# FFN stage: rounding of h shared between Vector and GpSimd, with the transpose and down-projection pipeline one tile deeper

A Trainium2 kernel in raw Bass, reviewed for correctness before it was run.

## The reference

~~~python
import numpy as np
import jax
import jax.numpy as jnp
def _softmax(x, axis=-1):
    return jax.nn.softmax(x, axis=axis)
def _gelu(x):
    return jax.nn.gelu(x, approximate=True)
def _silu(x):
    return jax.nn.silu(x)
def _sigmoid(x):
    return jax.nn.sigmoid(x)
def _layernorm(x, axis=-1, eps=1e-05):
    m = jnp.mean(x, axis=axis, keepdims=True)
    v = jnp.var(x, axis=axis, keepdims=True)
    return (x - m) / jnp.sqrt(v + eps)
def _scatter_add(tgt, idx, src, axis=0):
    return tgt.at[idx].add(src)
def _segment_sum(src, seg, n):
    return jax.ops.segment_sum(src, seg, n)
kernel_name = 'mk_prb_d1_jaxref_r4_7d77a6'
def setup_inputs(seed: int=0):
    np.random.seed(seed)
    _w = jnp.asarray
    def _L0_attn_setup():
        import jax, jax.numpy as jnp
        import numpy as np
        HEADS = 16
        DIM_HEAD = 64
        ROT_DIM = 32
        SCALE = DIM_HEAD ** (-0.5)
        def _rope(x):
            n = x.shape[2]
            inv_freq = 1.0 / 10000.0 ** (jnp.arange(0, ROT_DIM, 2, dtype=jnp.float32) / ROT_DIM)
            ang = jnp.arange(n, dtype=jnp.float32)[:, None] * inv_freq[None, :]
            cos, sin = (jnp.cos(ang), jnp.sin(ang))
            x_rot, x_pass = (x[..., :ROT_DIM], x[..., ROT_DIM:])
            x1 = x_rot[..., 0::2]
            x2 = x_rot[..., 1::2]
            y1 = x1 * cos - x2 * sin
            y2 = x2 * cos + x1 * sin
            y = jnp.stack([y1, y2], axis=-1).reshape(x_rot.shape)
            return jnp.concatenate([y, x_pass], axis=-1)
        key = jax.random.key(seed)
        ks = jax.random.split(key, 5)
        b, n, d = (4, 512, 256)
        inner = HEADS * DIM_HEAD
        return {'queries': jax.random.normal(ks[0], (b, n, d), jnp.float32), 'Wq': jax.random.normal(ks[1], (d, inner), jnp.float32) * d ** (-0.5), 'Wkv': jax.random.normal(ks[2], (d, 2 * inner), jnp.float32) * d ** (-0.5), 'Wout': jax.random.normal(ks[3], (inner, d), jnp.float32) * inner ** (-0.5), 'bout': jnp.zeros((d,), jnp.float32)}
    _L0_attn_in = _L0_attn_setup()
    def _L0_ffn_setup():
        import jax, jax.numpy as jnp
        import numpy as np
        BLOCK = 16
        _GRID = jnp.array([0.0, 0.5, 1.0, 1.5, 2.0, 3.0, 4.0, 6.0], dtype=jnp.float32)
        _MID = jnp.array([0.25, 0.75, 1.25, 1.75, 2.5, 3.5, 5.0], dtype=jnp.float32)
        def fp4_quant_dequant(x):
            shape = x.shape
            xb = x.reshape(shape[:-1] + (shape[-1] // BLOCK, BLOCK))
            scale = jnp.max(jnp.abs(xb), axis=-1, keepdims=True) / 6.0
            scale = jnp.maximum(scale, jnp.float32(1e-12))
            xn = xb / scale
            idx = jnp.searchsorted(_MID, jnp.abs(xn))
            q = _GRID[idx] * jnp.sign(xn) * scale
            return q.reshape(shape)
        def fp4_linear(x, w):
            xq = fp4_quant_dequant(x)
            wq = fp4_quant_dequant(w)
            return jnp.einsum('bsk,nk->bsn', xq, wq)
        key = jax.random.key(seed)
        k1, k2, k3, k4 = jax.random.split(key, 4)
        H, I = (256, 704)
        x = jax.random.normal(k1, (4, 1024, H), dtype=jnp.float32)
        w_gate = jax.random.normal(k2, (I, H), dtype=jnp.float32) * 0.02
        w_up = jax.random.normal(k3, (I, H), dtype=jnp.float32) * 0.02
        w_down = jax.random.normal(k4, (H, I), dtype=jnp.float32) * 0.02
        return {'x': x, 'w_gate': w_gate, 'w_up': w_up, 'w_down': w_down}
    _L0_ffn_in = _L0_ffn_setup()
    _d = {'L0_attn_queries': _L0_attn_in['queries'], 'L0_attn_Wq': _L0_attn_in['Wq'], 'L0_attn_Wkv': _L0_attn_in['Wkv'], 'L0_attn_Wout': _L0_attn_in['Wout'], 'L0_attn_bout': _L0_attn_in['bout'], 'L0_ffn_w_gate': _L0_ffn_in['w_gate'], 'L0_ffn_w_up': _L0_ffn_in['w_up'], 'L0_ffn_w_down': _L0_ffn_in['w_down']}
    _x0 = _d['L0_attn_queries']
    _d['L0_attn_queries'] = jax.random.normal(jax.random.fold_in(jax.random.key(seed), 1), (4, 1024, 256), dtype=_x0.dtype)
    del _x0
    return _d
def reference(L0_attn_queries, L0_attn_Wq, L0_attn_Wkv, L0_attn_Wout, L0_attn_bout, L0_ffn_w_gate, L0_ffn_w_up, L0_ffn_w_down):
    def _L0_attn_ref(queries, Wq, Wkv, Wout, bout):
        import jax, jax.numpy as jnp
        import numpy as np
        HEADS = 16
        DIM_HEAD = 64
        ROT_DIM = 32
        SCALE = DIM_HEAD ** (-0.5)
        def _rope(x):
            n = x.shape[2]
            inv_freq = 1.0 / 10000.0 ** (jnp.arange(0, ROT_DIM, 2, dtype=jnp.float32) / ROT_DIM)
            ang = jnp.arange(n, dtype=jnp.float32)[:, None] * inv_freq[None, :]
            cos, sin = (jnp.cos(ang), jnp.sin(ang))
            x_rot, x_pass = (x[..., :ROT_DIM], x[..., ROT_DIM:])
            x1 = x_rot[..., 0::2]
            x2 = x_rot[..., 1::2]
            y1 = x1 * cos - x2 * sin
            y2 = x2 * cos + x1 * sin
            y = jnp.stack([y1, y2], axis=-1).reshape(x_rot.shape)
            return jnp.concatenate([y, x_pass], axis=-1)
        b, n, _ = queries.shape
        q = queries @ Wq
        kv = queries @ Wkv
        k, v = jnp.split(kv, 2, axis=-1)
        split_heads = lambda t: t.reshape(b, n, HEADS, DIM_HEAD).transpose(0, 2, 1, 3)
        q, k, v = (split_heads(q), split_heads(k), split_heads(v))
        q, k = (_rope(q), _rope(k))
        sim = jnp.einsum('bhid,bhjd->bhij', q, k) * SCALE
        attn = jax.nn.softmax(sim, axis=-1)
        out = jnp.einsum('bhij,bhjd->bhid', attn, v)
        out = out.transpose(0, 2, 1, 3).reshape(b, n, HEADS * DIM_HEAD)
        return out @ Wout + bout
    def _L0_ffn_ref(x, w_gate, w_up, w_down):
        import jax, jax.numpy as jnp
        import numpy as np
        BLOCK = 16
        _GRID = jnp.array([0.0, 0.5, 1.0, 1.5, 2.0, 3.0, 4.0, 6.0], dtype=jnp.float32)
        _MID = jnp.array([0.25, 0.75, 1.25, 1.75, 2.5, 3.5, 5.0], dtype=jnp.float32)
        def fp4_quant_dequant(x):
            shape = x.shape
            xb = x.reshape(shape[:-1] + (shape[-1] // BLOCK, BLOCK))
            scale = jnp.max(jnp.abs(xb), axis=-1, keepdims=True) / 6.0
            scale = jnp.maximum(scale, jnp.float32(1e-12))
            xn = xb / scale
            idx = jnp.searchsorted(_MID, jnp.abs(xn))
            q = _GRID[idx] * jnp.sign(xn) * scale
            return q.reshape(shape)
        def fp4_linear(x, w):
            xq = fp4_quant_dequant(x)
            wq = fp4_quant_dequant(w)
            return jnp.einsum('bsk,nk->bsn', xq, wq)
        gate = fp4_linear(x, w_gate)
        y = fp4_linear(x, w_up)
        h = jax.nn.silu(gate) * y
        return fp4_linear(h, w_down)
    x = L0_attn_queries
    xn = _layernorm(x, axis=-1)
    x = x + _L0_attn_ref(xn, L0_attn_Wq, L0_attn_Wkv, L0_attn_Wout, L0_attn_bout) + _L0_ffn_ref(xn, L0_ffn_w_gate, L0_ffn_w_up, L0_ffn_w_down)
    return x
_drawn_inputs = setup_inputs
def setup_inputs(seed=0):
    import zlib
    import numpy as np
    out = dict(_drawn_inputs(seed))
    spreads = {'L0_attn_bout': (0.0, 0.1)}
    factors = {}
    for name, (base, spread) in spreads.items():
        noise = np.random.default_rng([zlib.crc32(name.encode()), seed]).standard_normal(out[name].shape)
        drawn = base * np.exp(spread * noise) if base else spread * noise
        out[name] = jnp.asarray(drawn.astype(out[name].dtype))
    for name, factor in factors.items():
        out[name] = (out[name] * factor).astype(out[name].dtype)
    return out
~~~

## The kernel before

This version passed the check below.

Parts that the change does not touch are left out, as marked.

~~~python
from contextlib import ExitStack
import numpy as np
import concourse.bass as bass
from concourse import mybir
F32 = mybir.dt.float32
F32R = mybir.dt.float32r
I32 = mybir.dt.int32
ALU = mybir.AluOpType
ACT = mybir.ActivationFunctionType
AX = mybir.AxisListType
P = 128
BATCH, SEQ, D = 4, 1024, 256
HEADS, DH, ROT = 16, 64, 32
INNER = HEADS * DH
FF = 704
BLOCK16 = 16
TOK = BATCH * SEQ
TILES = TOK // P
DC = D // P
FT = -(-FF // P)
FPAD = FT * P
FH = FF // 2
PAIRS = INNER // P
STEPS = BATCH * PAIRS
QT = SEQ // P
WP = 3 * P
GRP = 4
GCOL = GRP * P
SCALE = DH ** -0.5
EPS = 1e-5
EXPONENT = 0x7F800000
ROUND_AT = 1.5 * 2.0 ** 22
TIE_DOWN = 1.0 + 2.0 ** -21
HI, LO = 0, 1
PARTS = ((HI, HI), (LO, HI), (HI, LO))
class Chain:
    def __init__(self, eng, sem):
        self.eng, self.sem, self.base, self.n = eng, sem, 0, 0
    def turn(self, base):
        self.base, self.n = base, 0
    def mark(self, ins):
        ins.then_inc(self.sem, 1)
        self.n += 1
    def wait(self):
        self.eng.wait_ge(self.sem, self.base + self.n)
    def link(self, ins, beside=None):
        self.mark(ins)
        if beside:
# ... lines 49 to 52 left out
def spread(ap):
    return ap.unsqueeze(2).to_broadcast([P, ap.shape[1], BLOCK16])
def scale_steps(v, src, tmp):
    nb = src.shape[1] // BLOCK16
    amax, scale, inv = (a[:, 0:nb] for a in tmp[0:3])
# ... lines 58 to 62 left out
    ]
def block_scales(nc, chain, src, tmp, beside=()):
    for k, step in enumerate(scale_steps(nc.vector, src, tmp)):
        chain.link(step(), beside[k] if k < len(beside) else None)
def round_steps(v, m_v, src, dst, tmp):
    cols = src.shape[1]
    scale, inv = (a[:, 0:cols // BLOCK16] for a in tmp[1:3])
    y, m = (a[:, 0:cols] for a in tmp[3:5])
    return [
        lambda: v.tensor_tensor(blocks(y), blocks(src), spread(inv), ALU.mult),
        lambda: m_v.tensor_scalar(m.bitcast(I32), y.bitcast(I32), EXPONENT, None, ALU.bitwise_and),
        lambda: m_v.tensor_scalar(m, m, 1.0, ROUND_AT, ALU.max, ALU.mult),
        lambda: v.tensor_tensor(y, y, m, ALU.add),
        lambda: v.tensor_tensor(y, y, m, ALU.subtract),
        lambda: v.tensor_tensor(blocks(dst), blocks(y), spread(scale), ALU.mult),
    ]
def round_blocks(nc, chain, src, dst, tmp, beside=()):
    *steps, last = round_steps(nc.vector, nc.vector, src, dst, tmp)
    for k, step in enumerate(steps):
        chain.link(step(), beside[k] if k < len(beside) else None)
    return last()
SCALE_OPS = 4
ROUND_OPS = 5
X_OPS = SCALE_OPS + 2
QUANT_OPS = SCALE_OPS + ROUND_OPS
def weights_part(nc, sb, psum, sem, io, kept):
    w_in = sb("w_in", [P, 2, FT * D], F32)
    wd_in = sb("wd_in", [P, DC * FPAD], F32)
    wq8 = sb("wq8", [P, 2, FT * D], F32)
    wd8 = sb("wd8", [P, DC * FPAD], F32)
    y = sb("y", [P, FT * D], F32)
    m = sb("m", [P, FT * D], F32)
    amax = sb("amax", [P, FT * D // BLOCK16], F32)
    scale = sb("scale", [P, FT * D // BLOCK16], F32)
    inv = sb("inv", [P, FT * D // BLOCK16], F32)
    tmp = (amax, scale, inv, y, m)
    wp_in = sb("wp_in", [P, 2, DC * WP], F32)
    wp_hl = sb("wp_hl", [P, 2, 2, DC * WP], F32R)
    wo_in = sb("wo_in", [P, PAIRS * D], F32)
    stats = sb("stats", [P, TILES, 6], F32)
# ... lines 103 to 120 left out
    with nc.Block() as block:
        @block.sync
        def _(sp):
            full = FF // P
            for w, name in enumerate(("w_gate", "w_up")):
                rows = w_in[:, w, :].rearrange("p (t k) -> p t k", k=D)
                sp.dma_start(rows[:, 0:full, :],
                             io[name][0:full * P, :].rearrange("(t p) k -> p t k", p=P)).then_inc(w_ff_in[w], 16)
                sp.dma_start(rows[0:FF - full * P, full, :], io[name][full * P:FF, :]).then_inc(w_ff_in[w], 16)
            sp.dma_start(wd_in[:, :].rearrange("p (o k) -> p o k", o=DC)[:, :, 0:FF],
                         io["w_down"].rearrange("(o p) k -> p o k", p=P)).then_inc(w_ff_in[2], 16)
            sp.dma_start(ident[:, :], io["tables"][:, 0:P]).then_inc(tables_in, 16)
            sp.dma_start(x_all[:, :].rearrange("p (t d) -> p t d", d=D),
                         io["x"].rearrange("(t p) d -> p t d", p=P)).then_inc(x_in, 16)
# ... lines 135 to 152 left out
        @block.gpsimd
        def _(pool):
            used, full = FF % P, FF // P
            nc.gpsimd.memset(w_in[used:P, :, full * D:FT * D], 0.0).then_inc(pads, 1)
            pool.wait_ge(pads, 1)
            nc.gpsimd.memset(wd_in[:, :].rearrange("p (o k) -> p o k", o=DC)[:, :, FF:FPAD], 0.0).then_inc(pads, 1)
            for pr in range(PAIRS):
                u = pr % 2
                pool.wait_ge(wp_high, pr + 1)
                nc.gpsimd.tensor_tensor(wp_hl[:, u, LO, :], wp_in[:, u, :], wp_hl[:, u, HI, :].bitcast(F32),
                                        ALU.subtract).then_inc(wp_low, 1)
            pool.wait_ge(wo_high, 1)
            nc.gpsimd.tensor_tensor(wo[:, LO, :], wo_in[:, :], wo[:, HI, :].bitcast(F32), ALU.subtract)
        @block.vector
        def _(dve):
            chain = Chain(dve, chain_s)
            def low_parts(n):
                dve.wait_ge(high_out, n + 1)
                for src, dst in outputs(n, *units[n]):
                    last = nc.vector.tensor_tensor(dst[LO], src, dst[HI].bitcast(F32), ALU.subtract)
                last.then_inc(low_out, 1)
            def statistics(k):
                if k == 0:
                    dve.wait_ge(x_in, 16)
                for t in range(GRP * k, GRP * (k + 1)):
                    nc.vector.bn_stats(stats[:, t, :], x_all[:, t * D:(t + 1) * D]).then_inc(stats_done, 1)
            dve.wait_ge(pads, 2)
            beside = [lambda k=k: statistics(k) for k in range(TILES // GRP)]
            for w in range(2):
                dve.wait_ge(w_ff_in[w], 32)
                block_scales(nc, chain, w_in[:, w, :], tmp)
                round_blocks(nc, chain, w_in[:, w, :], wq8[:, w, :], tmp).then_inc(quantised, 1)
                if w == 1:
                    low_parts(0)
# ... lines 187 to 190 left out
            low_parts(3)
            round_blocks(nc, chain, wd_in[:, :], wd8[:, :], tmp, beside[4:8]).then_inc(quantised, 1)
            dve.wait_ge(tables_in, 48)
            for t in range(1, GRP):
                nc.vector.tensor_copy(kept["bout"][:, t * D:(t + 1) * D], kept["bout"][:, 0:D])
            dve.wait_ge(stats_done, TILES)
            v = nc.vector
            even, odd = stats[:, :, 1], stats[:, :, 4]
# ... lines 199 to 204 left out
            chain.link(v.scalar_tensor_tensor(out=var, in0=spread, scalar=1.0 / D, in1=diff, op0=ALU.mult, op1=ALU.add))
            v.tensor_scalar(var, var, EPS, None, ALU.add).then_inc(var_ready, 1)
            dve.wait_ge(sd_ready, 1)
            chain.link(v.reciprocal(root, root))
# ... lines 209 to 213 left out
        @block.scalar
        def _(act):
            def high_parts(n):
                act.wait_ge(turned, n + 1)
                for src, dst in outputs(n, *units[n]):
                    last = nc.scalar.activation(dst[HI], src, ACT.Copy)
                last.then_inc(high_out, 1)
            def high_pair(pr):
                u = pr % 2
                act.wait_ge(wp_loaded[u], 16 * (pr // 2 + 1))
                if pr >= 2:
                    act.wait_ge(wp_stored[u], 16 * (pr // 2))
                nc.scalar.activation(wp_hl[:, u, HI, :], wp_in[:, u, :], ACT.Copy).then_inc(wp_high, 1)
            for pairs, tiles in (((0, 1), (0, 1)), ((2, 3), (2, 3)), ((4, 5, 6, 7), ())):
                for pr in pairs:
                    high_pair(pr)
                for n in tiles:
                    high_parts(n)
            act.wait_ge(wo_loaded, 16)
            nc.scalar.activation(wo[:, HI, :], wo_in[:, :], ACT.Copy).then_inc(wo_high, 1)
            for n in range(4, len(units)):
                high_parts(n)
            act.wait_ge(var_ready, 1)
            nc.scalar.activation(ln[4][:, :], ln[3][:, :], ACT.Sqrt).then_inc(sd_ready, 1)
        @block.tensor
        def _(pe):
            pe.wait_ge(tables_in, 48)
            for n, (kind, w, c) in enumerate(units):
                pe.wait_ge(quantised, w + 1 if kind == "gu" else 3)
                if n >= 2:
                    pe.wait_ge(low_out, n - 1)
# ... lines 245 to 247 left out
                        last = nc.tensor.transpose(dst[:, t * P:(t + 1) * P],
                                                   wq8[:, w, t * D + c * P:t * D + (c + 1) * P], ident[:, :])
                else:
                    for j in range(c, min(c + 4, FT)):
                        for o in range(DC):
                            at = (j - c) * D + o * P
                            last = nc.tensor.transpose(dst[:, at:at + P],
                                                       wd8[:, o * FPAD + j * P:o * FPAD + (j + 1) * P], ident[:, :])
                last.then_inc(turned, 1)
def ffn_part(nc, sb, psum, sem, io, kept):
    NG = TILES // GRP
    xn = sb("xn", [P, 2, GRP * D], F32)
    xq = sb("xq", [P, 2, GRP * D], F32)
    tmp = tuple(sb(f"f_{name}", [P, GRP * D // n], F32)
                for name, n in (("amax", BLOCK16), ("scale", BLOCK16), ("inv", BLOCK16), ("y", 1), ("m", 1)))
    xtmp = tuple(sb(f"x_{name}", [P, GRP * D // n], F32)
                 for name, n in (("amax", BLOCK16), ("scale", BLOCK16), ("inv", BLOCK16), ("y", 1), ("m", 1)))
    xnT = sb("xnT", [P, GRP, 2, DC, P], F32R)
    xqT = sb("xqT", [P, GRP, 2, DC, P], F32R)
    sg = sb("sg", [P, FF], F32)
    h = sb("h", [P, FF], F32)
    hq = sb("hq", [P, FPAD], F32)
    hT = sb("hT", [P, 2, FT, P], F32R)
    xb = sb("xb", [P, 2, GRP * D], F32)
    res = sb("res", [P, 2, D], F32)
    turn = psum("turn", [P, 2 * 512], F32)
    x_ps = psum("x_ps", [P, 512], F32)
    gate_ps = psum("gate_ps", [P, 2, 512], F32)
    up_ps = psum("up_ps", [P, 2, 512], F32)
    down_ps = psum("down_ps", [P, 512], F32)
    chain_s, pool_chain = sem("f_chain"), sem("f_pool_chain")
    pad_zero, first_ready = sem("pad_zero"), sem("first_ready")
    x_normed, x_steps, y_ready, group_ready = sem("x_normed"), sem("x_steps"), sem("y_ready"), sem("group_ready")
    x_turned, x_high, x_low = sem("x_turned"), sem("x_high"), sem("x_low")
    xn_stored = sem("xn_stored")
    bias_added = sem("bias_added")
    gate_up, silu_done, h_done, hq_ready = sem("gate_up"), sem("silu_done"), sem("h_done"), sem("hq_ready")
    h_turned, h_high, h_low, down_done = sem("h_turned"), sem("h_high"), sem("h_low"), sem("down_done")
    res_ready, res_stored = sem("res_ready"), [sem(f"res_stored{i}") for i in range(2)]
    x_all, mean, rstd, ident = kept["x_all"], kept["mean"], kept["rstd"], kept["ident"]
    wgT, wdT = kept["wgT"], kept["wdT"]
    def groups(eng, group):
        group(0, 0)
        group(1, 1)
        with eng.Fori(1, NG // 2 - 1) as n:
            group(n * 2, 0)
            group(n * 2 + 1, 1)
        group(NG - 2, 0)
        group(NG - 1, 1)
    def ahead(g, k):
        return type(g) is not int or g + k < NG
    def x_parts(t):
        for to, c0 in ((xnT, 0), (xqT, 2 * P)):
            yield to[:, t], x_ps[:, c0:c0 + 2 * P].rearrange("p (c n) -> p c n", c=DC)
    with nc.Block() as block:
        @block.vector
        def _(dve):
            chain = Chain(dve, chain_s)
            def x_step(g, u, k):
                if k == 0:
                    dve.wait_ge(x_normed, g)
                else:
                    dve.wait_ge(x_steps, X_OPS * (g - 1) + k)
                if k == SCALE_OPS:
                    dve.wait_ge(y_ready, g)
                steps = (scale_steps(nc.vector, xn[:, u, :], xtmp)
                         + round_steps(nc.gpsimd, nc.vector, xn[:, u, :], xq[:, u, :], xtmp)[1:3])
                steps[k]().then_inc(x_steps, 1)
            def normalise(g, u, t):
                if t == 0:
                    if not (type(g) is int and g < 2):
                        dve.wait_ge(x_turned, GRP * (g - 1))
                        dve.wait_ge(group_ready, g - 1)
                at = g * GRP + t
                ins = nc.vector.tensor_scalar(
# ... lines 323 to 326 left out
                return ins
            def low_x(n, t, i):
                if i == 0:
                    dve.wait_ge(x_high, n + 1)
                to, src = list(x_parts(t))[i]
                ins = nc.vector.tensor_tensor(to[:, LO], src, to[:, HI].bitcast(F32), ALU.subtract)
                if i == 1:
                    ins.then_inc(x_low, 1)
            def low_h(n):
                dve.wait_ge(h_high, n + 1)
                nc.vector.tensor_tensor(hT[:, LO, :, :], turn[:, 0:FPAD].rearrange("p (c n) -> p c n", c=FT),
                                        hT[:, HI, :, :].bitcast(F32), ALU.subtract).then_inc(h_low, 1)
            def add_rest(g, u, t):
                dve.wait_ge(down_done, g * GRP + t + 1)
                dve.wait_ge(bias_added, g + 1)
                if not (type(g) is int and g * GRP + t < 2):
                    dve.wait_ge(res_stored[t % 2], 16 * (g * 2 + t // 2))
                nc.vector.tensor_tensor(res[:, t % 2, :], down_ps[:, 0:D], xb[:, u, t * D:(t + 1) * D],
                                        ALU.add).then_inc(res_ready, 1)
            def group(g, u):
                chain.turn(first_ops + g * GRP * QUANT_OPS)
                for t in range(GRP):
                    n = g * GRP + t
                    later = []
                    if t == 0 and ahead(g, 2):
                        for tile in range(GRP):
                            normalise(g + 2, u, tile)
                    if t == 0 and ahead(g, 2):
                        later = [lambda k=k: x_step(g + 2, u, k) for k in range(SCALE_OPS)]
                    if t == 2 and ahead(g, 2):
                        later = [lambda k=k: x_step(g + 2, u, k) for k in range(SCALE_OPS, X_OPS)]
                    dve.wait_ge(silu_done, n + 1)
                    nc.vector.tensor_tensor(h[:, :].rearrange("p (a n) -> p a n", a=2),
                                            sg[:, :].rearrange("p (a n) -> p a n", a=2),
                                            up_ps[:, :, 0:FH], ALU.mult).then_inc(h_done, 1)
                    dve.wait_ge(h_done, n + 1)
                    block_scales(nc, chain, h[:, :], tmp, later)
                    if not (type(n) is int and n == 0):
                        low_h(n - 1)
                    x_low_steps = [lambda i=i: low_x(n + GRP, t, i) for i in range(2)] if ahead(g, 1) else []
                    round_blocks(nc, chain, h[:, :], hq[:, 0:FF], tmp,
                                 [None] * 3 + x_low_steps).then_inc(hq_ready, 1)
                    if t:
                        add_rest(g, u, t - 1)
                    elif not (type(g) is int and g == 0):
                        add_rest(g - 1, 1 - u, GRP - 1)
            nc.vector.memset(hq[:, FF:FPAD], 0.0).then_inc(pad_zero, 1)
            for t in range(GRP):
                chain.mark(normalise(0, 0, t))
            chain.wait()
            block_scales(nc, chain, xn[:, 0, :], tmp)
            round_blocks(nc, chain, xn[:, 0, :], xq[:, 0, :], tmp).then_inc(first_ready, 1)
            first_ops = chain.n
            for t in range(GRP):
                normalise(1, 1, t)
            for k in range(X_OPS):
                x_step(1, 1, k)
            for t in range(GRP):
                for i in range(2):
                    low_x(t, t, i)
            groups(dve, group)
            low_h(TILES - 1)
            add_rest(NG - 1, 1, GRP - 1)
        @block.gpsimd
        def _(pool):
            chain = Chain(pool, pool_chain)
            def prepare(g, u):
                chain.turn((g - 1) * 2)
                scaled, _, _, added, rounded, last = round_steps(nc.gpsimd, nc.vector, xn[:, u, :], xq[:, u, :], xtmp)
                pool.wait_ge(x_steps, X_OPS * (g - 1) + SCALE_OPS)
                scaled().then_inc(y_ready, 1)
                pool.wait_ge(x_steps, X_OPS * g)
                chain.link(added())
                chain.link(rounded())
                last().then_inc(group_ready, 1)
            def bias(g, u):
                nc.gpsimd.tensor_tensor(xb[:, u, :], x_all[:, bass.ds(g * GRP * D, GRP * D)], kept["bout"][:, :],
                                        ALU.add).then_inc(bias_added, 1)
            def group(g, u):
                if ahead(g, 1) and not (type(g) is int and g == 0):
                    pool.wait_ge(res_ready, g * GRP)
                if ahead(g, 2):
                    prepare(g + 2, u)
                if ahead(g, 1):
                    bias(g + 1, 1 - u)
            prepare(1, 1)
            bias(0, 0)
            groups(pool, group)
        @block.scalar
        def _(act):
            def high_x(n, t):
                act.wait_ge(x_turned, n + 1)
                if t == 0 and not (type(n) is int and n == 0):
                    act.wait_ge(xn_stored, 4 * n)
                for to, src in x_parts(t):
                    ins = nc.scalar.activation(to[:, HI], src, ACT.Copy)
                ins.then_inc(x_high, 1)
            def silu(n):
                act.wait_ge(gate_up, n + 1)
                if not (type(n) is int and n == 0):
                    act.wait_ge(h_done, n)
                nc.scalar.activation(sg[:, :].rearrange("p (a n) -> p a n", a=2), gate_ps[:, :, 0:FH],
                                     ACT.Silu).then_inc(silu_done, 1)
            def group(g, u):
                for t in range(GRP):
                    n = g * GRP + t
                    if t + 1 < GRP or ahead(g, 1):
                        silu(n + 1)
                    if ahead(g, 1):
                        high_x(n + GRP, t)
                    act.wait_ge(h_turned, n + 1)
                    if not (type(n) is int and n == 0):
                        act.wait_ge(down_done, n)
                    nc.scalar.activation(hT[:, HI, :, :], turn[:, 0:FPAD].rearrange("p (c n) -> p c n", c=FT),
                                         ACT.Copy).then_inc(h_high, 1)
            for t in range(GRP):
                high_x(t, t)
            silu(0)
            groups(act, group)
        @block.tensor
        def _(pe):
            def turn_x(n, u, t):
                if not (type(n) is int and n == 0):
                    pe.wait_ge(x_low, n)
                for i, src in enumerate((xn, xq)):
                    for c in range(DC):
                        ins = nc.tensor.transpose(x_ps[:, (DC * i + c) * P:(DC * i + c + 1) * P],
                                                  src[:, u, t * D + c * P:t * D + (c + 1) * P], ident[:, :])
                ins.then_inc(x_turned, 1)
            def gate_and_up(n, t):
                pe.wait_ge(x_low, n + 1)
                for w, ps in enumerate((gate_ps, up_ps)):
                    if not (type(n) is int and n == 0):
                        pe.wait_ge(h_done if w else silu_done, n)
                    for a in range(2):
                        k = 0
                        for xs, ws in PARTS:
                            for c in range(DC):
                                ins = nc.tensor.matmul(ps[:, a, 0:FH], xqT[:, t, xs, c, :],
                                                       wgT[:, ws, c, w, a * FH:(a + 1) * FH],
                                                       start=k == 0, stop=k == 3 * DC - 1)
                                k += 1
                ins.then_inc(gate_up, 1)
            def down(n):
                pe.wait_ge(h_low, n + 1)
                if not (type(n) is int and n == 0):
                    pe.wait_ge(res_ready, n)
                k = 0
                for hs, ws in PARTS:
                    for j in range(FT):
                        ins = nc.tensor.matmul(down_ps[:, 0:D], hT[:, hs, j, :], wdT[:, ws, j * D:(j + 1) * D],
                                               start=k == 0, stop=k == 3 * FT - 1)
                        k += 1
                ins.then_inc(down_done, 1)
            def group(g, u):
                for t in range(GRP):
                    n = g * GRP + t
                    if t + 1 < GRP or ahead(g, 1):
                        gate_and_up(n + 1, (t + 1) % GRP)
                    if ahead(g, 1):
                        if t == 0:
                            pe.wait_ge(group_ready, g + 1)
                        turn_x(n + GRP, 1 - u, t)
                    if not (type(n) is int and n == 0):
                        down(n - 1)
                    pe.wait_ge(hq_ready, n + 1)
                    for j in range(FT):
                        ins = nc.tensor.transpose(turn[:, j * P:(j + 1) * P], hq[:, j * P:(j + 1) * P], ident[:, :])
                    ins.then_inc(h_turned, 1)
            pe.wait_ge(pad_zero, 1)
            pe.wait_ge(first_ready, 1)
            for t in range(GRP):
                turn_x(t, 0, t)
            gate_and_up(0, 0)
            groups(pe, group)
            down(TILES - 1)
        @block.sync
        def _(sp):
            def store_x(g):
                sp.wait_ge(x_low, (g + 1) * GRP)
                sp.dma_start(io["xn_scratch"][bass.ds(g * GRP, GRP)].rearrange("t p n -> p t n"),
                             xnT[:, :, :, :, :].rearrange("p t h c n -> p t (h c n)").bitcast(F32)).then_inc(xn_stored, 16)
            def group(g, more):
                for t in range(GRP):
                    n = g * GRP + t
                    if more and t == GRP - 1:
                        store_x(g + 1)
                    sp.wait_ge(res_ready, n + 1)
                    sp.dma_start(io["part_scratch"][bass.ds(n, 1)].rearrange("t p n -> p (t n)"),
                                 res[:, t % 2, :]).then_inc(res_stored[t % 2], 16)
            store_x(0)
            with sp.Fori(0, NG - 1) as g:
                group(g, True)
            group(NG - 1, False)
            sp.wait_ge(xn_stored, 16 * NG)
            for u in range(2):
                sp.wait_ge(res_stored[u], 16 * TILES // 2)
def attention_part(nc, sb, psum, sem, io, kept):
    ident, rope = kept["ident"], kept["rope"]
# ... lines 526 to 557 left out
    PROJECT = {slot: t for t, slot in enumerate((0, 1, 3, 5, 7, 9, 10, 11))}
    TURN = {slot: t for t, slot in enumerate((2, 4, 6, 8, 10, 11, 12, 13))}
    LAST_TURN = max(TURN)
    assert LAST_TURN < 2 * QT - 2
    def turn_at(i, last):
        if i not in TURN or last:
            return None
# ... lines 565 to 581 left out
    with nc.Block() as block:
        @block.tensor
        def _(pe):
            def project(s, a, t):
# ... lines 586 to 595 left out
                ins.then_inc(projected, 1)
            def turn(s, t, bank):
                pe.wait_ge(rotated, s * QT + t + 1)
                pe.wait_ge(passed, s * QT + t + 1)
# ... lines 600 to 613 left out
            def values(first_step, s, gg, j, va, head, buf):
# ... lines 615 to 623 left out
                ins.then_inc(pv_done, 1)
            def half_step(s, a, first, last):
                for i in range(2 * QT):
                    pe.wait_ge(exp_done, 16 * s + i + 1)
# ... lines 628 to 665 left out
        @block.scalar
        def _(act):
            def split_v(s, a, t, first):
                act.wait_ge(projected, s * QT + t + 1)
                plain = a_ps[:, 0:4 * DH].rearrange("p (c k n) -> p c k n", c=4, k=1)[:, :, :, ROT:DH]
                nc.scalar.activation(yrot[:, t % 2, :, :, ROT:DH], plain.to_broadcast([P, 4, 2, DH - ROT]),
                                     ACT.Copy).then_inc(passed, 1)
                if not first:
                    act.wait_ge(pv_done, 16 * (s - 1) + t // 2 - 3)
                nc.scalar.activation(v_hl[a][:, t, :, HI, :], a_ps[:, 2 * P:3 * P].rearrange("p (c n) -> p c n", c=2),
                                     ACT.Copy).then_inc(v_high, 1)
            def split_qk(s, a, t, bank):
                act.wait_ge(qk_turned, s * QT + t + 1)
                nc.scalar.activation(q_hl[a][:, :, t * P:(t + 1) * P], q_view(bank), ACT.Copy, scale=SCALE)
                nc.scalar.activation(k_hi[a][:, :, t * P:(t + 1) * P], k_view(bank), ACT.Copy).then_inc(qk_high, 1)
            def exponent(n, i):
                act.wait_ge(max_done, n)
                nc.scalar.activation(prob[i % 2][:, :], s_ps[i % 2][:, :, :].rearrange("p a n -> p (a n)"), ACT.Exp,
                                     bias=neg_max[:, i % 2:i % 2 + 1],
                                     accum_out=sums[:, i % 8:i % 8 + 1]).then_inc(exp_done, 1)
            def move_low(groups):
                act.wait_ge(pv_done, groups * GRP)
                nc.scalar.activation(lowsum[:, :], o_ps[DH:P, :], ACT.Copy).then_inc(low_moved, 1)
            def half_step(s, a, first, last):
                for i in range(2 * QT):
                    gg, j = divmod(i, GRP)
# ... lines 692 to 695 left out
                    for half in range(3):
                        if half == turn_at(i, last):
                            split_qk(s + 1, 1 - a, TURN[i], a_ps)
                        if half == 2:
                            break
                        act.wait_ge(turned, 32 * s + 2 * i + half + 1)
                        nc.scalar.activation(pT[gg % 2][:, HI, 4 * half:4 * half + 4, j * P:(j + 1) * P],
                                             t_ps[half][:, :].rearrange("p (k n) -> p k n", k=4),
                                             ACT.Copy).then_inc(high_out, 1)
                    if i in PROJECT and not last:
                        split_v(s + 1, 1 - a, PROJECT[i], first)
# ... lines 707 to 716 left out
        def _(dve):
            def rotate(s, a, t):
# ... lines 719 to 723 left out
                nc.vector.tensor_tensor(v_hl[a][:, t, :, LO, :], a_ps[:, 2 * P:3 * P].rearrange("p (c n) -> p c n", c=2),
                                        v_hl[a][:, t, :, HI, :].bitcast(F32), ALU.subtract).then_inc(v_low, 1)
            def split_qk(s, a, t, bank):
                dve.wait_ge(qk_high, s * QT + t + 1)
# ... lines 728 to 742 left out
            def invert(groups, buf, free):
# ... lines 744 to 746 left out
                nc.vector.reciprocal(inv_sum[:, buf * GRP:(buf + 1) * GRP],
                                     sums[:, buf * GRP:(buf + 1) * GRP]).then_inc(inv_done, 1)
            def half_step(s, a, first, last):
                for i in range(2 * QT):
                    gg, j = divmod(i, GRP)
# ... lines 752 to 760 left out
                    for half in range(2):
                        dve.wait_ge(high_out, 32 * s + 2 * i + half + 1)
                        to = pT[gg % 2][:, :, 4 * half:4 * half + 4, j * P:(j + 1) * P]
                        nc.vector.tensor_tensor(to[:, LO], t_ps[half][:, :].rearrange("p (k n) -> p k n", k=4),
                                                to[:, HI].bitcast(F32), ALU.subtract).then_inc(low_out, 1)
                    if turn_at(i, last) == 2:
                        split_qk(s + 1, 1 - a, TURN[i], a_ps)
# ... lines 768 to 780 left out
        @block.gpsimd
        def _(pool):
            def add_products(s, t):
                pool.wait_ge(products, s * QT + t + 1)
                pairs = ab[:, t % 2, :, :, :].rearrange("p c k (j e) -> p c k j e", e=2)
                out = yrot[:, t % 2, :, :, 0:ROT].rearrange("p c k (j e) -> p c k j e", e=2)
# ... lines 787 to 790 left out
                ins.then_inc(rotated, 1)
                pool.wait_ge(rotated, s * QT + t + 1)
            def normalise(groups, head, buf, loads, free):
                pool.wait_ge(o_added, groups)
                pool.wait_ge(inv_spread[buf], 16 * loads)
                if free:
                    pool.wait_ge(o_stored[buf], 16 * (loads - 1))
                rows = slice(head * DH, (head + 1) * DH)
                nc.gpsimd.tensor_tensor(o_norm[rows, buf, :], o_raw[rows, buf, :], inv_row[rows, buf, :],
                                        ALU.mult).then_inc(normed, 1)
                pool.wait_ge(normed, groups)
            def half_step(s, a, first, last):
                for i in range(2 * QT):
                    gg, j = divmod(i, GRP)
# ... lines 805 to 870 left out
def output_part(nc, sb, psum, sem, io, kept):
# ... lines 872 to 880 left out
    stored = [sem(f"stored{i}") for i in range(2)]
    def turns(eng, step):
        for u in range(2):
            step(0, u, True)
# ... lines 885 to 887 left out
    with nc.Block() as block:
# ... lines 889 to 913 left out
        @block.scalar
        def _(act):
            def step(b, u, first):
                act.wait_ge(o_loaded[u], 16 * (b + 1))
                if not first:
                    act.wait_ge(mult_done, GRP * (b * 2 + u - 1))
                for t in range(GRP):
                    nc.scalar.activation(o_hl[u][:, HI, :, t * P:(t + 1) * P], o_in[u][:, :, t * P:(t + 1) * P],
                                         ACT.Copy).then_inc(o_high, 1)
            turns(act, step)
        @block.vector
        def _(dve):
            def split(n, u):
                for t in range(GRP):
                    cols = slice(t * P, (t + 1) * P)
                    dve.wait_ge(o_high, n * GRP + t + 1)
                    nc.vector.tensor_tensor(o_hl[u][:, LO, :, cols], o_in[u][:, :, cols],
                                            o_hl[u][:, HI, :, cols].bitcast(F32), ALU.subtract).then_inc(o_low, 1)
            def sums(b, u, first):
                dve.wait_ge(rest_loaded[u], 16 * (b + 1))
                if not first:
                    dve.wait_ge(stored[u], 16 * b)
                for t in range(GRP):
                    dve.wait_ge(mult_done, (b * 2 + u) * GRP + t + 1)
                    nc.vector.tensor_tensor(out[u][:, t, :], ps[t][:, 0:D], rest[u][:, t, :], ALU.add).then_inc(out_ready, 1)
            split(0, 0)
            split(1, 1)
# ... lines 941 to 952 left out
        def _(pe):
            def step(b, u, first):
                for t in range(GRP):
                    pe.wait_ge(o_low, (b * 2 + u) * GRP + t + 1)
# ... lines 957 to 966 left out
def build(nc, io):
    with ExitStack() as whole:
        def keep(name, shape, dt):
            return whole.enter_context(nc.sbuf_tensor(name, shape, dt))
        def sem(name):
            return whole.enter_context(nc.semaphore(name))
# ... lines 973 to 977 left out
        def part(body):
            with ExitStack() as ctx:
                body(nc,
                     lambda name, shape, dt: ctx.enter_context(nc.sbuf_tensor(name, shape, dt)),
                     lambda name, shape, dt: ctx.enter_context(nc.psum_tensor(name, shape, dt)),
                     sem, io, kept)
        with ExitStack() as early:
            def hold(name, shape, dt):
                kept[name] = early.enter_context(nc.sbuf_tensor(name, shape, dt))
# ... lines 987 to 1003 left out
def kernel(L0_attn_queries, L0_attn_Wq, L0_attn_Wkv, L0_attn_Wout, L0_attn_bout, L0_ffn_w_gate, L0_ffn_w_up, L0_ffn_w_down):
# ... lines 1005 to 1022 left out
    io = {k[len("in_"):]: nc.dram_tensor(k, a.shape, F32, kind="ExternalInput").ap() for k, a in arrays.items()}
    io["out"] = nc.dram_tensor("out", (TILES, P, D), F32, kind="ExternalOutput").ap()
    io["wp_scratch"] = nc.dram_tensor("wp_scratch", (PAIRS, P, 2, DC * WP), F32).ap()
    io["xn_scratch"] = nc.dram_tensor("xn_scratch", (TILES, P, 2 * DC * P), F32).ap()
    io["part_scratch"] = nc.dram_tensor("part_scratch", (TILES, P, D), F32).ap()
    io["o_scratch"] = nc.dram_tensor("o_scratch", (STEPS, P, SEQ), F32).ap()
    io["inv_scratch"] = nc.dram_tensor("inv_scratch", (2, GCOL), F32).ap()
# ... lines 1030 to 1033 left out
~~~

## The change

The change takes load off the Vector engine in the FFN loop by giving GpSimd the last two rounding steps of `h`, the subtract and the rescale into `hq`. To hide that hand-over, the later stages run one tile further behind: PE turns tile n-1 and runs `down(n - 2)`, ScalarE copies the high part of tile n-1, and Vector does `low_h(n - 2)` and the residual add of tile n-2. The block scales of `h` get two buffers, and GpSimd's preparation of the next x group is spread over the tiles t = 1 to 3 of a group.

~~~diff
--- before.py
+++ after.py
@@ -81,11 +81,10 @@
     for k, step in enumerate(steps):
         chain.link(step(), beside[k] if k < len(beside) else None)
     return last()
 SCALE_OPS = 4
-ROUND_OPS = 5
 X_OPS = SCALE_OPS + 2
-QUANT_OPS = SCALE_OPS + ROUND_OPS
+H_OPS = SCALE_OPS + 3
 def weights_part(nc, sb, psum, sem, io, kept):
     w_in = sb("w_in", [P, 2, FT * D], F32)
     wd_in = sb("wd_in", [P, DC * FPAD], F32)
     wq8 = sb("wq8", [P, 2, FT * D], F32)
@@ -259,8 +258,9 @@
     xn = sb("xn", [P, 2, GRP * D], F32)
     xq = sb("xq", [P, 2, GRP * D], F32)
     tmp = tuple(sb(f"f_{name}", [P, GRP * D // n], F32)
                 for name, n in (("amax", BLOCK16), ("scale", BLOCK16), ("inv", BLOCK16), ("y", 1), ("m", 1)))
+    scales = sb("h_scales", [P, 2, FF // BLOCK16], F32)
     xtmp = tuple(sb(f"x_{name}", [P, GRP * D // n], F32)
                  for name, n in (("amax", BLOCK16), ("scale", BLOCK16), ("inv", BLOCK16), ("y", 1), ("m", 1)))
     xnT = sb("xnT", [P, GRP, 2, DC, P], F32R)
     xqT = sb("xqT", [P, GRP, 2, DC, P], F32R)
@@ -275,8 +275,9 @@
     gate_ps = psum("gate_ps", [P, 2, 512], F32)
     up_ps = psum("up_ps", [P, 2, 512], F32)
     down_ps = psum("down_ps", [P, 512], F32)
     chain_s, pool_chain = sem("f_chain"), sem("f_pool_chain")
+    h_summed, h_rounded = sem("h_summed"), sem("h_rounded")
     pad_zero, first_ready = sem("pad_zero"), sem("first_ready")
     x_normed, x_steps, y_ready, group_ready = sem("x_normed"), sem("x_steps"), sem("y_ready"), sem("group_ready")
     x_turned, x_high, x_low = sem("x_turned"), sem("x_high"), sem("x_low")
     xn_stored = sem("xn_stored")
@@ -295,8 +296,10 @@
         group(NG - 2, 0)
         group(NG - 1, 1)
     def ahead(g, k):
         return type(g) is not int or g + k < NG
+    def h_tmp(t):
+        return tmp[0], scales[:, t % 2, :], *tmp[2:]
     def x_parts(t):
         for to, c0 in ((xnT, 0), (xqT, 2 * P)):
             yield to[:, t], x_ps[:, c0:c0 + 2 * P].rearrange("p (c n) -> p c n", c=DC)
     with nc.Block() as block:
@@ -343,34 +346,40 @@
                     dve.wait_ge(res_stored[t % 2], 16 * (g * 2 + t // 2))
                 nc.vector.tensor_tensor(res[:, t % 2, :], down_ps[:, 0:D], xb[:, u, t * D:(t + 1) * D],
                                         ALU.add).then_inc(res_ready, 1)
             def group(g, u):
-                chain.turn(first_ops + g * GRP * QUANT_OPS)
+                chain.turn(first_ops + g * GRP * H_OPS)
                 for t in range(GRP):
                     n = g * GRP + t
+                    early = type(n) is int and n < 2
                     later = []
                     if t == 0 and ahead(g, 2):
                         for tile in range(GRP):
                             normalise(g + 2, u, tile)
-                    if t == 0 and ahead(g, 2):
                         later = [lambda k=k: x_step(g + 2, u, k) for k in range(SCALE_OPS)]
                     if t == 2 and ahead(g, 2):
                         later = [lambda k=k: x_step(g + 2, u, k) for k in range(SCALE_OPS, X_OPS)]
                     dve.wait_ge(silu_done, n + 1)
                     nc.vector.tensor_tensor(h[:, :].rearrange("p (a n) -> p a n", a=2),
                                             sg[:, :].rearrange("p (a n) -> p a n", a=2),
                                             up_ps[:, :, 0:FH], ALU.mult).then_inc(h_done, 1)
                     dve.wait_ge(h_done, n + 1)
-                    block_scales(nc, chain, h[:, :], tmp, later)
+                    block_scales(nc, chain, h[:, :], h_tmp(t), later)
+                    if not early:
+                        low_h(n - 2)
                     if not (type(n) is int and n == 0):
-                        low_h(n - 1)
-                    x_low_steps = [lambda i=i: low_x(n + GRP, t, i) for i in range(2)] if ahead(g, 1) else []
-                    round_blocks(nc, chain, h[:, :], hq[:, 0:FF], tmp,
-                                 [None] * 3 + x_low_steps).then_inc(hq_ready, 1)
-                    if t:
-                        add_rest(g, u, t - 1)
-                    elif not (type(g) is int and g == 0):
-                        add_rest(g - 1, 1 - u, GRP - 1)
+                        dve.wait_ge(hq_ready, n)
+                    scaled, masked, bounded, summed, _, _ = round_steps(nc.vector, nc.vector, h[:, :], hq[:, 0:FF], h_tmp(t))
+                    for step in (scaled, masked, bounded):
+                        chain.link(step())
+                    summed().then_inc(h_summed, 1)
+                    if ahead(g, 1):
+                        for i in range(2):
+                            low_x(n + GRP, t, i)
+                    if t >= 2:
+                        add_rest(g, u, t - 2)
+                    elif not early:
+                        add_rest(g - 1, 1 - u, GRP + t - 2)
             nc.vector.memset(hq[:, FF:FPAD], 0.0).then_inc(pad_zero, 1)
             for t in range(GRP):
                 chain.mark(normalise(0, 0, t))
             chain.wait()
@@ -384,33 +393,48 @@
             for t in range(GRP):
                 for i in range(2):
                     low_x(t, t, i)
             groups(dve, group)
-            low_h(TILES - 1)
-            add_rest(NG - 1, 1, GRP - 1)
+            for t in (GRP - 2, GRP - 1):
+                low_h(TILES - GRP + t)
+                add_rest(NG - 1, 1, t)
         @block.gpsimd
         def _(pool):
             chain = Chain(pool, pool_chain)
-            def prepare(g, u):
-                chain.turn((g - 1) * 2)
+            def x_steps_of(g, u):
                 scaled, _, _, added, rounded, last = round_steps(nc.gpsimd, nc.vector, xn[:, u, :], xq[:, u, :], xtmp)
-                pool.wait_ge(x_steps, X_OPS * (g - 1) + SCALE_OPS)
-                scaled().then_inc(y_ready, 1)
-                pool.wait_ge(x_steps, X_OPS * g)
-                chain.link(added())
-                chain.link(rounded())
-                last().then_inc(group_ready, 1)
+                def scale():
+                    pool.wait_ge(x_steps, X_OPS * (g - 1) + SCALE_OPS)
+                    scaled().then_inc(y_ready, 1)
+                def add_and_subtract():
+                    chain.turn((g - 1) * 2)
+                    pool.wait_ge(x_steps, X_OPS * g)
+                    chain.link(added())
+                    chain.link(rounded())
+                return scale, add_and_subtract, lambda: last().then_inc(group_ready, 1)
+            def round_h(n, t):
+                *_, rounded, last = round_steps(nc.gpsimd, nc.vector, h[:, :], hq[:, 0:FF], h_tmp(t))
+                pool.wait_ge(h_summed, n + 1)
+                rounded().then_inc(h_rounded, 1)
+                if not (type(n) is int and n == 0):
+                    pool.wait_ge(h_turned, n)
+                pool.wait_ge(h_rounded, n + 1)
+                last().then_inc(hq_ready, 1)
             def bias(g, u):
                 nc.gpsimd.tensor_tensor(xb[:, u, :], x_all[:, bass.ds(g * GRP * D, GRP * D)], kept["bout"][:, :],
                                         ALU.add).then_inc(bias_added, 1)
             def group(g, u):
-                if ahead(g, 1) and not (type(g) is int and g == 0):
-                    pool.wait_ge(res_ready, g * GRP)
-                if ahead(g, 2):
-                    prepare(g + 2, u)
-                if ahead(g, 1):
-                    bias(g + 1, 1 - u)
-            prepare(1, 1)
+                x_work = x_steps_of(g + 2, u) if ahead(g, 2) else (None,) * 3
+                for t in range(GRP):
+                    if t == GRP - 1 and ahead(g, 1) and not (type(g) is int and g == 0):
+                        pool.wait_ge(res_ready, g * GRP)
+                    if t and x_work[t - 1]:
+                        x_work[t - 1]()
+                    if t == GRP - 1 and ahead(g, 1):
+                        bias(g + 1, 1 - u)
+                    round_h(g * GRP + t, t)
+            for work in x_steps_of(1, 1):
+                work()
             bias(0, 0)
             groups(pool, group)
         @block.scalar
         def _(act):
@@ -420,8 +444,14 @@
                     act.wait_ge(xn_stored, 4 * n)
                 for to, src in x_parts(t):
                     ins = nc.scalar.activation(to[:, HI], src, ACT.Copy)
                 ins.then_inc(x_high, 1)
+            def high_h(n):
+                act.wait_ge(h_turned, n + 1)
+                if not (type(n) is int and n == 0):
+                    act.wait_ge(down_done, n)
+                nc.scalar.activation(hT[:, HI, :, :], turn[:, 0:FPAD].rearrange("p (c n) -> p c n", c=FT),
+                                     ACT.Copy).then_inc(h_high, 1)
             def silu(n):
                 act.wait_ge(gate_up, n + 1)
                 if not (type(n) is int and n == 0):
                     act.wait_ge(h_done, n)
@@ -433,17 +463,15 @@
                     if t + 1 < GRP or ahead(g, 1):
                         silu(n + 1)
                     if ahead(g, 1):
                         high_x(n + GRP, t)
-                    act.wait_ge(h_turned, n + 1)
                     if not (type(n) is int and n == 0):
-                        act.wait_ge(down_done, n)
-                    nc.scalar.activation(hT[:, HI, :, :], turn[:, 0:FPAD].rearrange("p (c n) -> p c n", c=FT),
-                                         ACT.Copy).then_inc(h_high, 1)
+                        high_h(n - 1)
             for t in range(GRP):
                 high_x(t, t)
             silu(0)
             groups(act, group)
+            high_h(TILES - 1)
         @block.tensor
         def _(pe):
             def turn_x(n, u, t):
                 if not (type(n) is int and n == 0):
@@ -466,8 +494,13 @@
                                                        wgT[:, ws, c, w, a * FH:(a + 1) * FH],
                                                        start=k == 0, stop=k == 3 * DC - 1)
                                 k += 1
                 ins.then_inc(gate_up, 1)
+            def turn_h(n):
+                pe.wait_ge(hq_ready, n + 1)
+                for j in range(FT):
+                    ins = nc.tensor.transpose(turn[:, j * P:(j + 1) * P], hq[:, j * P:(j + 1) * P], ident[:, :])
+                ins.then_inc(h_turned, 1)
             def down(n):
                 pe.wait_ge(h_low, n + 1)
                 if not (type(n) is int and n == 0):
                     pe.wait_ge(res_ready, n)
@@ -486,20 +519,20 @@
                     if ahead(g, 1):
                         if t == 0:
                             pe.wait_ge(group_ready, g + 1)
                         turn_x(n + GRP, 1 - u, t)
+                    if not (type(n) is int and n < 2):
+                        down(n - 2)
                     if not (type(n) is int and n == 0):
-                        down(n - 1)
-                    pe.wait_ge(hq_ready, n + 1)
-                    for j in range(FT):
-                        ins = nc.tensor.transpose(turn[:, j * P:(j + 1) * P], hq[:, j * P:(j + 1) * P], ident[:, :])
-                    ins.then_inc(h_turned, 1)
+                        turn_h(n - 1)
             pe.wait_ge(pad_zero, 1)
             pe.wait_ge(first_ready, 1)
             for t in range(GRP):
                 turn_x(t, 0, t)
             gate_and_up(0, 0)
             groups(pe, group)
+            down(TILES - 2)
+            turn_h(TILES - 1)
             down(TILES - 1)
         @block.sync
         def _(sp):
             def store_x(g):
~~~

## The check

The check is the build for the chip, then a run in the instruction-level simulator with its race detector on. The run must end, and the outputs must be finite and agree with the reference within bounds. The ways it can end:

A. it passes
B. a data race: two accesses to the same memory (SBUF, PSUM or DRAM) that nothing orders, a PSUM bank conflict among them
C. a semaphore race: a wait that different increments can meet, or an increment or clear that is not ordered with a wait and can change what the wait sees
D. deadlock or hang: instructions wait on each other for ever, whether the build finds the cycle, the simulator stops, or the run times out
E. NaN or inf turns up in an output or on the way
F. wrong values: finite, but they differ from the reference by more than the check allows
G. a read of memory that was never written or still holds another tile's data, or an access out of bounds
H. the build refuses the kernel: no space, an operand or instruction that the hardware rules do not allow, or a check of the builder such as low-precision accumulation
I. the chip stops the program with an error

## The review, before the run

**Highest risk: cross-engine order with the deeper pipeline.** Vector, GpSimd, ScalarE and PE were all re-timed. The SP program is unchanged, so its in-order waits must be checked against the new production times.

SP's `group(g, more)` waits `sp.wait_ge(res_ready, n + 1)` for each tile. Only at `t == GRP - 1` does it first issue `store_x(g + 1)`. So in trip g = 0, `store_x(1)` sits behind the t = 2 wait, `res_ready >= 3`.

`res_ready` is incremented only in `add_rest`:
- Before, tile n ended with the add for tile n-1. The third increment came at the end of Vector tile 3.
- Now tile n ends with the add for tile n-2. Tile 2 does the add for tile 0, and tile 3 does the add for tile 1, which leaves `res_ready` = 2. The third add is `add_rest(g - 1, 1 - u, GRP + t - 2)` at tile 4 (g = 1, t = 0).

In that tile, `low_x(n + GRP, t, i)`, that is `low_x(8, 0, 0)`, comes before `add_rest`. It executes `dve.wait_ge(x_high, n + 1)` and so needs 9. After the prologue and group 0, `x_high` is 8.

The ninth increment is ScalarE's `high_x(8, 0)`. Because t == 0 it first runs `act.wait_ge(xn_stored, 4 * n)` = 32. `xn_stored` is 16 after `store_x(0)`; the other 16 come from `store_x(1)`.

The cycle closes:
- SP waits for `res_ready` 3 and has not reached `store_x(1)`.
- ScalarE waits for `xn_stored` 32.
- Vector waits for `x_high` 9 and has not reached the add that would make `res_ready` 3.

No other instruction increments any of the three semaphores. `ahead(1, 1)` is true, so `low_x` is not skipped. `store_x(1)`'s own condition, `x_low >= 8`, is already met at Vector tile 3; only SP's program order holds it back. In the old order `res_ready` 3 came in tile 3, before `high_x(8, 0)` was needed.

**Does anything stop earlier?** Tiles 0 to 3 run:
- `turn_h(0)` in PE tile 1 needs `hq_ready` 1 from `round_h(0)`.
- `low_h(0)` in Vector tile 2 needs `h_high` 1 from ScalarE tile 1.
- `down(0)` needs `h_low` 1.
- `round_h(1)` needs `h_turned` 1.

All of these are available.

**Checked and found safe:**
- Chain counts: `first_ops` = 13, then 4 + 3 links per tile match `H_OPS` = 7. `summed` is not linked and carries `h_summed`.
- `y` and `m`: Vector rewrites them after `dve.wait_ge(hq_ready, n)`, so GpSimd has finished tile n-1.
- `scales[:, t % 2, :]`: its reader of tile n-2 finished before Vector passed `hq_ready >= n-1` in tile n-1.
- `hq`: `pool.wait_ge(h_turned, n)` keeps the rewrite after PE's read, and `hq_ready` orders the opposite direction.
- `turn` PSUM banks: `down(n - 2)` waits `h_low >= n-1` before `turn_h(n - 1)`, so both readers of the old tile are done.
- `hT`: `high_h` waits `down_done` for the previous tile, and `low_h` follows through `h_high`.
- `down_ps`: `down(n)` waits `res_ready >= n`, and the add waits `down_done`.
- `xb`: `bias` at t = 3 waits `res_ready >= g * GRP`, reached in Vector tile 4g+1.
- x preparation: `y_ready` comes at GpSimd t = 1 and Vector needs it at t = 2, with no cycle. `group_ready` comes at t = 3, before the next group needs it.
- GpSimd operands are all SBUF. Shapes are 704 columns and 44 scales, and the extra SBUF is 352 bytes per partition.
- Numerics: the same six rounding operations in the same order.

The place that deserves the least trust is SP's position of `store_x(g + 1)` against the later `add_rest`.

Chances: A 2%, B 2%, C 1%, D 92%, E 0%, F 1%, G 1%, H 1%, I 0%.

Forecast: D

## The result

The version deadlocked.

~~~text
DeadlockException: Deadlock detected!
simulate(): machine quiescent with 42 timeline(s) still parked — deadlock:
  core 0 I-10745: parked on SemWait { wait: SyncWait { sync_type: semaphore, id: 145, ant_name: Some("res_ready"), wait_mode: sem_ge_reg, wait_value: None, wait_reg: Some("SP_tmp_3500") }, receive_overhead_ns: 0 }
  core 0 I-1528: parked on SemWait { wait: SyncWait { sync_type: semaphore, id: 124, ant_name: Some("h_summed"), wait_mode: sem_ge_imm, wait_value: Some(6), wait_reg: None }, receive_overhead_ns: 35 }
  core 0 I-1530: parked on DeviceAcquire { device: Engine { engine: Pool, component: WAIT_STAGE }, role: OTHER, parts: DeviceParts { mask: 65535, mode: 0 } }
  core 0 I-1777: parked on SemWait { wait: SyncWait { sync_type: semaphore, id: 135, ant_name: Some("xn_stored"), wait_mode: sem_ge_imm, wait_value: Some(32), wait_reg: None }, receive_overhead_ns: 8 }
  core 0 I-1778: parked on DeviceAcquire { device: Engine { engine: Activation, component: WAIT_STAGE }, role: OTHER, parts: DeviceParts { mask: 65535, mode: 0 } }
  core 0 I-1780: parked on DeviceAcquire { device: Engine { engine: Activation, component: WAIT_STAGE }, role: OTHER, parts: DeviceParts { mask: 65535, mode: 0 } }
  core 0 I-2311: parked on DeviceAcquire { device: Engine { engine: PE, component: WAIT_STAGE }, role: OTHER, parts: DeviceParts { mask: 65535, mode: 0 } }
  core 0 I-2311: parked on SemWait { wait: SyncWait { sync_type: semaphore, id: 139, ant_name: Some("h_done"), wait_mode: sem_ge_imm, wait_value: Some(6), wait_reg: None }, receive_overhead_ns: 29 }
  core 0 I-2312: parked on DeviceAcquire { device: Engine { engine: PE, component: WAIT_STAGE }, role: OTHER, parts: DeviceParts { mask: 65535, mode: 0 } }
  core 0 I-2313: parked on DeviceAcquire { device: Engine { engine: PE, component: WAIT_STAGE }, role: OTHER, parts: DeviceParts { mask: 65535, mode: 0 } }
  core 0 I-2314: parked on DeviceAcquire { device: Engine { engine: PE, component: WAIT_STAGE }, role: OTHER, parts: DeviceParts { mask: 65535, mode: 0 } }
  core 0 I-2315: parked on DeviceAcquire { device: Engine { engine: PE, component: WAIT_STAGE }, role: OTHER, parts: DeviceParts { mask: 65535, mode: 0 } }
  core 0 I-2316: parked on DeviceAcquire { device: Engine { engine: PE, component: WAIT_STAGE }, role: OTHER, parts: DeviceParts { mask: 65535, mode: 0 } }
  core 0 I-2317: parked on DeviceAcquire { device: Engine { engine: PE, component: WAIT_STAGE }, role: OTHER, parts: DeviceParts { mask: 65535, mode: 0 } }
[cut]
~~~

## The repair

A later version passed the same check. Against the failing version:

~~~diff
--- before.py
+++ after.py
@@ -536,19 +536,19 @@
         @block.sync
         def _(sp):
             def store_x(g):
                 sp.wait_ge(x_low, (g + 1) * GRP)
                 sp.dma_start(io["xn_scratch"][bass.ds(g * GRP, GRP)].rearrange("t p n -> p t n"),
                              xnT[:, :, :, :, :].rearrange("p t h c n -> p t (h c n)").bitcast(F32)).then_inc(xn_stored, 16)
             def group(g, more):
                 for t in range(GRP):
                     n = g * GRP + t
-                    if more and t == GRP - 1:
+                    if more and t == GRP - 2:
                         store_x(g + 1)
                     sp.wait_ge(res_ready, n + 1)
                     sp.dma_start(io["part_scratch"][bass.ds(n, 1)].rearrange("t p n -> p (t n)"),
                                  res[:, t % 2, :]).then_inc(res_stored[t % 2], 16)
             store_x(0)
             with sp.Fori(0, NG - 1) as g:
                 group(g, True)
             group(NG - 1, False)
             sp.wait_ge(xn_stored, 16 * NG)
~~~

## Why

The fault is an ordering mismatch. The change makes each residual add one tile later, but SP still issues the x store behind a wait on one of those adds.

The order in the code, engine by engine:

- **Vector, tile n.** `summed().then_inc(h_summed, 1)` comes first, then `low_x(n + GRP, t, i)`, then the add. The add is now `add_rest(g, u, t - 2)` or `add_rest(g - 1, 1 - u, GRP + t - 2)`. Only `add_rest` increments `res_ready`.
- **SP, trip g = 0.** It waits for `res_ready` 1, 2 and 3 with `sp.wait_ge(res_ready, n + 1)`. Only in the t = 3 pass does `if more and t == GRP - 1` reach `store_x(1)`. `xn_stored` is incremented only by these stores.
- **ScalarE, tile 4.** `silu(5)` comes first, then `high_x(8, 0)`. The latter runs `act.wait_ge(xn_stored, 4 * n)`, which is 32, before the copies that make `x_high` 9.

The counts follow. Vector tile 2 adds tile 0 and tile 3 adds tile 1, so `res_ready` is 2 when tile 4 begins. The third increment stands at the end of tile 4, behind `low_x(8, 0, 0)`, which needs `x_high` 9. `store_x(0)` has brought `xn_stored` to 16. SP therefore waits for Vector, Vector for ScalarE and ScalarE for SP.

Before the change the third add came at the end of tile 3. `low_x(7, 3, i)` had already brought `x_low` to 8 there, so SP could go on to `store_x(1)`.

The message fits:

- SP is parked on `res_ready` with its value in `SP_tmp_3500`, as expected inside its `Fori`.
- The wait for `xn_stored` 32 is 4 * 8, so it belongs to `high_x(8, 0)`.
- `h_summed` 6 is the wait of `round_h(5)`. Vector has made five increments and stops in tile 4 after the fifth.
- The PE wait for `h_done` 6 is in `gate_and_up(6)`. Vector would make the sixth `h_done` in tile 5.

The last two waits are consequences and not part of the cycle.

The repair is one line: `GRP - 1` becomes `GRP - 2` in SP's `group`. `store_x(g + 1)` now stands after the wait for `res_ready` 4g + 2 and before the wait for 4g + 3.

The add that makes 4g + 2 ends Vector tile 4g + 3. That is also the tile in which `x_low` reaches 4(g + 2). Neither condition depends on `high_x` of the group after, so the store can start and `xn_stored` reaches its count. ScalarE then copies, Vector passes `low_x`, and the add for tile 4g + 2 follows.

This cures the fault. The store keeps its own wait, `sp.wait_ge(x_low, (g + 1) * GRP)`, and ScalarE keeps its `xn_stored` wait before overwriting `xnT`. The one ordering removed is the store's place behind SP's wait for `res_ready` 4g + 3, which the x store does not need, and the repaired version passed.

The rest of the change was not altered by the repair: the work given to GpSimd, the two `scales` buffers, the chain counts, and the order of `turn_h` and `down`. None of it had to be undone. The later add is the part that closed the cycle.

The cut listing does not show Vector's parked wait, and SP's register value is not printed. `x_high` 9 and `res_ready` 3 are counted from the code.

## On a chip

The kernel would hang on a chip too, because three in-order engine programs each wait on a semaphore that only another of them can raise. This rests on the code, and on the Trainium skill's page "Debugging Trainium Hangs", which names an unsatisfiable set of semaphore waits as a cause of hangs. No run on a chip is shown.

## The review in hindsight

The review was right in both letter and cause. The deciding step was to check the one engine whose program the change did not touch: "The SP program is unchanged, so its in-order waits must be checked against the new production times." It then counted `res_ready` tile by tile to 2 and placed the third add behind `low_x(8, 0, 0)`. From there it followed `x_high` 9 and `xn_stored` 32 back to SP.

It also noted that `store_x(1)` has its own condition met and is held only by program order. That is exactly what the one-line repair changes. The tool's `xn_stored` 32 confirms the ScalarE link, and `h_summed` 6 confirms that Vector got as far as tile 4. The list of things found safe agrees with the outcome, since the repaired version keeps all of it and passes. No real flaw shows.

## What to carry to other kernels

When a change makes a pipeline stage one trip later, recount every wait on that stage's semaphore, above all in engine programs that the change leaves alone. If an in-order queue carries two kinds of work, a wait for one kind also holds back work of the other kind queued behind it, even when that work's own condition is met. Write the engines' instructions in order around the first steady trip with real semaphore values, and follow each wait to its producer until it ends or returns.
